# A change to a kernel

A Trainium2 kernel in raw Bass. Each change is traced through the code before it is run; then its result is given, and at the end why.

## The inputs

The reference program's inputs, by name, type and shape:

~~~text
x: float32 [8, 256, 512]
ctx_2048: float32 [8, 256, 512]
mask_Bx1x2048_fk1: float32 [8, 1, 512]
L0_attn_Wq: float32 [512, 512]
L0_attn_Wk: float32 [512, 512]
L0_attn_Wv: float32 [512, 512]
L0_attn_Wu: float32 [512, 512]
L0_attn_Wo: float32 [512, 512]
L0_xattn_Wq: float32 [256, 256]
L0_xattn_bq: float32 [256]
L0_xattn_Wk: float32 [256, 256]
L0_xattn_bk: float32 [256]
L0_xattn_Wv: float32 [256, 256]
L0_xattn_bv: float32 [256]
L0_ffn_router_weight: float32 [16, 512]
L0_ffn_router_bias: float32 [16]
L0_ffn_gate_up_proj: float32 [16, 512, 1024]
L0_ffn_gate_up_proj_bias: float32 [16, 1024]
L0_ffn_down_proj: float32 [16, 512, 512]
L0_ffn_down_proj_bias: float32 [16, 512]
~~~

## The kernel

This version passes the check below. Parts that the changes do not touch are left out, as marked.

~~~python
import math
from contextlib import ExitStack
import concourse.bass as bass
from concourse import mybir
F32 = mybir.dt.float32
F32R = mybir.dt.float32r
I32 = mybir.dt.int32
U32 = mybir.dt.uint32
ALU = mybir.AluOpType
ACT = mybir.ActivationFunctionType
AX = mybir.AxisListType
P = 128
B, L, D = 8, 256, 512
TOK = B * L
NT = TOK // P
# ... lines 16 to 23 left out
def wait_apart(engine, registers, constant, *waits):
    values = []
    for (_, value), register in zip(waits, registers):
        if not isinstance(value, int):
# ... lines 28 to 62 left out
def attention(nc, A, S, x, R, V, stage, ident, consts2_loaded, in_loaded):
    H, DH, C, T = 16, 16, 2 * P, D
    NC, NG = T // P, 4
# ... lines 66 to 70 left out
    RING, SLOTS, PARTS = 3, 3, 2
    DV = 32
    INV_SCALE = DV ** -0.5
    GROUPS, TPG = 4, 4
    GT = TPG * P
    WQ, WK, WV, WU, WO = range(5)
    LAST = GROUPS - 1
    with ExitStack() as ctx:
# ... lines 79 to 91 left out
        w_split = [stack[:, WQ], stack[:, WK], stack[:, WV], w_u[:], w_o[:]]
# ... lines 93 to 99 left out
        u_sb = sb("u_sb", [P, TPG, D])
        kv_mask = sb("kv_mask", [P, P])
        kv_sb = sb("kv_sb", [P, KC, P])
        o_pair = sb("o_pair", [P, 2, D])
        o_sq, o_norm = o_pair[:, 0], o_pair[:, 1]
        o_ss = sb("o_ss", [P, H])
        o_rn = sb("o_rn", [P, H])
        o_sb = sb("o_sb", [P, D])
        oT_split = sb("oT_split", [P, 2, KC, P], F32R)
        y_sb = sb("y_sb", [P, D])
        stats = sb("stats", [P, 6])
        mean_var = sb("mean_var", [P, 2])
        rstd = sb("rstd", [P, 1])
        minus_half = sb("minus_half", [P, H])
        w2, bias_qk, bias_v, mask_col, m_rows = (
            V["w2"], V["bias_qk"], V["bias_v"], V["mask_col"], V["m_rows"])
        row_parts, pen_rows, row_max, den = V["row_parts"], V["pen_rows"], V["row_max"], V["den"]
        max_parts, max_rows = V["max_parts"].bitcast(F32R), V["max_rows"][0:32].bitcast(F32R)
        w_qk = sb("w_qk", [P, 2, 2, 2, P])
        full = sb("full", [P, 2, T])
        stats2 = sb("stats2", [P, 2, 6])
        mean_var2 = sb("mean_var2", [P, 2, 2])
        rstd2 = sb("rstd2", [P, 2])
        minus_half2 = sb("minus_half2", [P, 2])
        q_stack, k_stack = stack[:, :, 0], stack[:, :, 1]
        num_sb = late[:, 0].rearrange("p (a b) t -> p a b t", a=2)
        inv_sb, xT_r = late[:, 1, 0:2], late[:, 1, 2:4].rearrange("p a (c t) -> p a c t", c=KC)
        parts = xT_raw.bitcast(F32R).rearrange("p (a b) t -> p a b t", a=2)
        v_stage = k_sb[:].rearrange("p a (b c) -> p a b c", b=2)
        ctx_in = [V["ctx"], v_sb[:]]
        mask_in = [V["mask"]] + [u_sb[:, i] for i in range(3)]
        o_all, inv = o_pair, y_sb[:, 0:H * T // P]
        ps_a = [ctx.enter_context(nc.psum_tensor(f"ps_a{i}", [P, 2, T], F32)) for i in range(2)]
        ps_b = [ctx.enter_context(nc.psum_tensor(f"ps_b{i}", [P, T], F32)) for i in range(RING)]
# ... lines 134 to 140 stand in the diff
            last = isinstance(t, int) and t >= NT - 2
            return (ps_u, ps_kv) if last else (ps_t, ps_w)
        w_loaded = [sem("w_loaded_even"), sem("w_loaded_odd")]
        consts_loaded = sem("consts_loaded")
        w_hi = sem("w_hi")
        w_lo = [sem(f"w_lo{w}") for w in range(5)]
        xT_loaded = sem("xT_loaded")
        xT_hi = sem("xT_hi")
        xT_lo = sem("xT_lo")
        x_loaded = [sem("x_loaded_even"), sem("x_loaded_odd")]
        q_made, q_kept = sem("q_made"), sem("q_kept")
        proj_made = sem("proj_made")
        k_kept, v_kept, u_kept = sem("k_kept"), sem("v_kept"), sem("u_kept")
        kv_made, kv_kept = sem("kv_made"), sem("kv_kept")
        o_made, o_squared, o_summed, o_scale, o_normed, o_gated = (
            sem("o_made"), sem("o_squared"), sem("o_summed"), sem("o_scale"), sem("o_normed"), sem("o_gated"))
        t_made, t_hi, t_lo = sem("t_made"), sem("t_hi"), sem("t_lo")
        y_made, y_added, y_stats, y_moments, y_rstd, x1_made = (
            sem("y_made"), sem("y_added"), sem("y_stats"), sem("y_moments"), sem("y_rstd"), sem("x1_made"))
        half_set, pool_step, clamp = sem("half_set"), sem("pool_step"), sem("clamp")
        w_turned = sem("w_turned")
        row_step, rows_made, rows_stored = sem("row_step"), sem("rows_made"), sem("rows_stored")
        consts_set = sem("consts2_set")
        ctx_loaded = [sem(f"ctx_loaded{i}") for i in range(2)]
        mask_loaded = [sem(f"mask_loaded{i}") for i in range(4)]
        b_made, b_kept = sem("b_made"), sem("b_kept")
        first_step, first_lo = sem("first_step"), sem("first_lo")
        qk_masked, qk_hi, qk_lo = sem("qk_masked"), sem("qk_hi"), sem("qk_lo")
        stack_loaded = [[sem(f"stack_loaded{i}{qk}") for qk in "qk"] for i in range(SLOTS)]
        rows_loaded = [sem(f"rows_loaded{i}") for i in range(SLOTS)]
        a_made = [sem("a_made0"), sem("a_made1")]
        a_kept = [sem("a_kept0"), sem("a_kept1")]
# ... lines 173 to 217 left out
        def _(sp):
# ... lines 219 to 236 left out
            def free_half(b, o):
# ... lines 238 to 241 left out
                if 2 * b + o >= SLOTS:
                    last = 2 * b + o - SLOTS
                    sp.wait_ge(b_made, USE["exp", LEAD * last + LEAD - 1, 3] + 1)
            def load_rows(b, o):
                slot, turn = half_of(b, o)
                free_half(b, o)
                for qk in range(2):
                    stack = (q_stack, k_stack)[qk][:].bitcast(F32)
                    n, rows = ((5, S["rows_q"]), (3 if turn else 7, S["rows_k"]))[qk]
                    for e in range(2):
                        at = 64 * e + 3 * DH
                        sp.dma_start(stack[at:at + n, slot], rows[0:n, b].unsqueeze(1).to_broadcast([n, 4, T])).then_inc(
                            rows_loaded[slot], 16)
            def move_parts(b, i):
                k, o, qk = 4 * b + i, i // 2, i % 2
                slot, _ = half_of(b, o)
# ... lines 258 to 263 left out
                for e in range(2):
                    for block, j in enumerate((0, 1, qk)):
                        at = 64 * e + DH * block
                        sp.dma_start(stack[at:at + DH, slot].rearrange("r p t -> r (p t)"),
                                     parts[64 * e:64 * e + 64, k % PARTS, j].bitcast(F32)).then_inc(
                            stack_loaded[slot][qk], 16)
# ... lines 270 to 301 left out
            load_w(WK)
            sp.dma_start(kv_mask[:], A["kv_mask"]).then_inc(consts_loaded, 16)
            sp.dma_start(ident[:], A["ident"]).then_inc(consts_loaded, 16)
            load_w(WV)
            load_w(WU)
            def load_xT(g):
                sp.wait_ge(xT_lo, TPG * g)
# ... lines 309 to 363 left out
        def _(pool):
            def split(b, i):
# ... lines 366 to 372 left out
                if k >= PARTS:
                    slot, turn = half_of((k - 2) // 4, (k - 2) % 4 // 2)
                    pool.wait_ge(stack_loaded[slot][k % 2], 16 * 6 * (turn + 1))
# ... lines 376 to 417 left out
            def split_x(g, i):
                pool.wait_ge(xT_hi, TPG * g + i + 1)
# ... lines 420 to 422 left out
            for w in (WQ, WV, WO):
# ... lines 424 to 426 left out
            def head_scale(t):
                pool.wait_ge(o_summed, t + 1)
                nc.gpsimd.tensor_tensor(o_rn[:], o_ss[:], minus_half[:], ALU.pow).then_inc(o_scale, 1)
            def gate(t, slot):
                pool.wait_ge(o_normed, t + 1)
                pool.wait_ge(u_kept, t + 1)
                if not (isinstance(t, int) and t < 1):
                    pool.wait_ge(t_made, t)
                nc.gpsimd.tensor_tensor(o_sb[:], o_norm, u_sb[:, slot], ALU.mult).then_inc(o_gated, 1)
            def token_rstd(t):
                pool.wait_ge(y_moments, t + 1)
                nc.gpsimd.tensor_tensor(rstd[:], mean_var[:, 1:2], minus_half[:, 0:1], ALU.pow).then_inc(y_rstd, 1)
            def load_x(t, slot):
                if not (isinstance(t, int) and t < 2):
                    pool.wait_ge(y_added, t - 1)
                pool.dma_start(x_tok[:, slot], A["x"][bass.ds(t * P, P), :]).then_inc(x_loaded[slot], 16)
            def group(g, first, last):
                t = TPG * g
                if first:
                    load_x(0, 0)
                    load_x(1, 1)
                else:
                    head_scale(t - 1)
                    gate(t - 1, 3)
                    token_rstd(t - 2)
                    load_x(t, 0)
                    token_rstd(t - 1)
                    load_x(t + 1, 1)
                if not last:
                    split_x(g + 1, 0)
                    split_x(g + 1, 1)
# ... lines 458 to 473 stand in the diff
                group(g, False, False)
            group(GROUPS - 1, False, True)
            head_scale(NT - 1)
            gate(NT - 1, 3)
            pool.wait_ge(proj_made, 3 * NT)
            nc.gpsimd.memset(v_aug, 1.0).then_inc(consts_set, 1)
            pool.wait_ge(consts_set, 2)
            fill_v(0, 0)
            token_rstd(NT - 2)
            fill_v(0, 1)
            token_rstd(NT - 1)
            split(1, 0)
            split(1, 1)
            for b in range(B):
                if b >= 2:
                    normalize(b - 2)
                if b + 1 < B:
                    split(b + 1, 2)
                    split(b + 1, 3)
                    fill_v(b + 1, 0)
                    fill_v(b + 1, 1)
                if b >= 1:
                    finish_heads(b - 1)
                if b + 2 < B:
                    split(b + 2, 0)
                    split(b + 2, 1)
            normalize(B - 2)
            finish_heads(B - 1)
            normalize(B - 1)
        @block.scalar
        def _(act):
# ... lines 505 to 516 left out
            def keep_v(b, c):
                if b >= 1:
                    act.wait_ge(v_filled, NC * (b - 1) + 2 * (c // 2) + 2)
                src = bank("v", b, c)
                nc.scalar.activation(v_stage[:, c // 2, c % 2], src[:, 0:C], ACT.Copy).then_inc(b_kept, 1)
# ... lines 522 to 526 left out
            def load_max(G):
                act.wait_ge(b_kept, USE["max", G] + 1)
                slot, _ = half_of(G // NG, G % NG // 2)
                pairs = slice(2 * (G % 2), 2 * (G % 2) + 2)
                for e in range(2):
                    row = 64 * e + ROWS_A
                    act.dma_start(q_stack[row:row + 2, slot, pairs].bitcast(F32).rearrange("r p t -> r (p t)"),
# ... lines 534 to 555 left out
            def split_w(w):
                act.wait_ge(w_loaded[w % 2], 16 * (w // 2 + 1))
                nc.scalar.activation(w_split[w][:, 0], w_raw[:, w % 2], ACT.Copy).then_inc(w_hi, 1)
            def split_x(g, i, first=False):
                act.wait_ge(xT_loaded, 16 * g + 16)
                if not first:
                    act.wait_ge(proj_made, 3 * (TPG * (g - 1) + i + 1))
                cols = slice(i * P, i * P + P)
                nc.scalar.activation(xT_split[:, 0, :, cols], xT_raw[:, :, cols], ACT.Copy).then_inc(xT_hi, 1)
            def q_block(g, m):
                act.wait_ge(q_made, KC * g + m + 1)
                nc.scalar.activation(qT[:, m], q_banks[m][:], ACT.Relu, scale=INV_SCALE).then_inc(q_kept, 1)
            def keep_k(t, slot):
                act.wait_ge(proj_made, 3 * t + 1)
                nc.scalar.activation(k_sb[:, slot % 2], ps_k[:], ACT.Relu, scale=INV_SCALE).then_inc(k_kept, 1)
            def keep_u(t, slot):
                act.wait_ge(proj_made, 3 * t + 3)
                nc.scalar.activation(u_sb[:, slot], ps_u[:], ACT.Silu).then_inc(u_kept, 1)
            def square(t, o_bank):
                act.wait_ge(o_made, t + 1)
                if not (isinstance(t, int) and t < 1):
                    act.wait_ge(o_summed, t)
                nc.scalar.activation(o_sq, o_bank[:], ACT.Square).then_inc(o_squared, 1)
            def keep_oT(t):
                act.wait_ge(t_made, t + 1)
                if not (isinstance(t, int) and t < 1):
                    act.wait_ge(y_made, t)
                nc.scalar.activation(oT_split[:, 0], out_banks(t)[0].rearrange("p (c t) -> p c t", c=KC),
                                     ACT.Copy).then_inc(t_hi, 1)
            def group(g, first, last):
                t = TPG * g
                if not first:
# ... lines 588 to 599 stand in the diff
                        for h in range(2):
                            keep_qk(0, i, h)
                if first:
                    split_w(WO)
                keep_k(t, 0)
                keep_u(t, 0)
                if not last:
                    split_x(g + 1, 0)
                keep_k(t + 1, 1)
# ... lines 609 to 626 stand in the diff
                split_x(0, i, True)
            for w in (WK, WV, WU):
                split_w(w)
            group(0, True, False)
            with act.Fori(1, GROUPS - 1) as g:
                group(g, False, False)
            group(GROUPS - 1, False, True)
            keep_qk(0, 2, 0)
            square(NT - 1, ps_u)
            keep_qk(0, 2, 1)
            keep_qk(0, 3, 0)
            keep_qk(0, 3, 1)
            keep_oT(NT - 2)
            for c in range(NC):
                keep_v(0, c)
            keep_oT(NT - 1)
            for h in range(2):
                keep_qk(1, 0, h)
            keep_max(0)
            load_max(0)
            for h in range(2):
                keep_qk(1, 1, h)
            act.wait_ge(rows_stored, 16 * 6)
            for n in range(N):
                b, s = n // STEPS, n % STEPS
                exps(n, 0)
                if s % NC == 1 and n > NC:
                    keep_o(n // NC - 1)
                if s % NC == 1 and n // NC + 1 < NG * B:
                    keep_max(n // NC + 1)
                exps(n, 1)
                if s % NC == 1 and n // NC + 1 < NG * B:
# ... lines 659 to 663 left out
                if s in (6, 7, 10, 11) and b + 1 < B:
                    keep_v(b + 1, (6, 7, 10, 11).index(s))
# ... lines 666 to 676 left out
        def _(dve):
# ... lines 678 to 698 left out
            def reduces(k):
                G = k // NC
                out = row_max[:, G % 2].rearrange("p (e i c) -> p e i c", e=2, i=2)
                for i in range(2):
                    dve.wait_ge(a_made[i], k + 1)
                    nc.vector.tensor_reduce(out[:, :, i, k % NC], ps_a[i][:], AX.X, ALU.max, negate=True).then_inc(
                        a_kept[i], 1)
                if k % NC == NC - 1:
                    for i in range(2):
                        dve.wait_ge(a_kept[i], k + 1)
                    if G >= 2:
                        dve.wait_ge(b_made, USE["max", G - 2] + 1)
                    whole = row_max[:, G % 2].rearrange("p (e x) -> p e x", e=2)
                    cut = max_parts[:, G % 2].rearrange("p (e j x) -> p e j x", e=2, j=2)
                    nc.vector.tensor_copy(cut[:, :, 0], whole).then_inc(max_hi, 1)
                    dve.wait_ge(max_hi, G + 1)
                    nc.vector.tensor_tensor(cut[:, :, 1], whole, cut[:, :, 0].bitcast(F32),
                                            ALU.subtract).then_inc(max_lo, 1)
            def invert(b):
                for i in range(2):
                    dve.wait_ge(o_moved[i], 80 * 2 * (b + 1))
                nc.vector.reciprocal(inv, den[:, b % 2]).then_inc(inv_made, 1)
            def moments(b):
                dve.wait_ge(y2_added, 2 * b + 2)
                for i in range(2):
                    nc.vector.bn_stats(stats2[:, i], num_sb[:, b % 2, i]).then_inc(y2_stats, 1)
                dve.wait_ge(y2_stats, 2 * b + 2)
                for i in range(2):
                    nc.vector.bn_aggr(mean_var2[:, i], stats2[:, i]).then_inc(y2_aggr, 1)
                dve.wait_ge(y2_aggr, 2 * b + 2)
                nc.vector.tensor_scalar(mean_var2[:, :, 1], mean_var2[:, :, 1], LN_EPS, None, ALU.add).then_inc(
                    y2_moments, 1)
            held = spare_registers(dve, "held1", 1)
            def keep_v(t, slot):
                dve.wait_ge(proj_made, 3 * t + 2)
                nc.vector.tensor_copy(v_sb[:, slot % 2], ps_v[:]).then_inc(v_kept, 1)
            def keep_kv(b):
                dve.wait_ge(kv_made, b + 1)
                if not (isinstance(b, int) and b < 1):
                    dve.wait_ge(o_made, 2 * b)
# ... lines 739 to 745 stand in the diff
                nc.vector.tensor_reduce(o_ss[:], o_sq.rearrange("p (h d) -> p h d", h=H), AX.X,
# ... lines 747 to 754 stand in the diff
                nc.vector.tensor_tensor(o_norm.rearrange("p (h d) -> p h d", h=H),
                                        o_bank[:].rearrange("p (h d) -> p h d", h=H),
                                        o_rn[:].unsqueeze(2).to_broadcast([P, H, DV]),
                                        ALU.mult).then_inc(o_normed, 1)
            def keep_oT(t):
# ... lines 760 to 768 stand in the diff
                dve.wait_ge(y_added, t + 1)
                nc.vector.bn_stats(stats[:], y_sb[:]).then_inc(y_stats, 1)
                wait_apart(dve, held, (half_set, 1), (y_stats, 3 * t + 1))
                nc.vector.bn_aggr(mean_var[:], stats[:]).then_inc(y_stats, 1)
# ... lines 773 to 780 stand in the diff
                                        ALU.subtract, ALU.mult).then_inc(y_stats, 1)
# ... lines 782 to 811 stand in the diff
                nc.vector.tensor_tensor(xT_split[:, 1, :, cols], xT_raw[:, :, cols],
                                        xT_split[:, 0, :, cols].bitcast(F32), ALU.subtract).then_inc(xT_lo, 1)
            for w in (WK, WU):
                dve.wait_ge(w_hi, w + 1)
                nc.vector.tensor_tensor(w_split[w][:, 1], w_raw[:, w % 2], w_split[w][:, 0].bitcast(F32),
                                        ALU.subtract).then_inc(w_lo[w], 1)
            dve.wait_ge(consts_loaded, 32)
            dve.wait_ge(half_set, 1)
            group(0, True)
            dve.wait_ge(consts2_loaded, 16 * CONST_DMAS)
            for qk in range(2):
                for c in range(2):
                    for o in range(2):
                        nc.vector.tensor_copy(w_qk[:, qk, c, o].rearrange("r (e d p) -> r e d p", e=2, d=DH),
                                              w2[:, qk, c, o * P:(o + 1) * P].rearrange("r (p e d) -> r e d p", p=4, e=2))\
                            .then_inc(w_turned, 1)
            make_rows()
            with dve.Fori(1, LAST) as g:
# ... lines 830 to 845 stand in the diff
                if n + LEAD < N:
                    reduces(n + LEAD)
                if s == 1 and b >= 2:
                    moments(b - 2)
                if s == 7 and b >= 1:
                    invert(b - 1)
            moments(B - 2)
            invert(B - 1)
            moments(B - 1)
            dve.wait_ge(R["loaded"], 80)
            dve.wait_ge(b_kept, len(USE))
            nc.vector.tensor_tensor(R["logits"][:], R["logits"][:], R["b"][:].unsqueeze(1).to_broadcast([P, NT, E_]),
                                    ALU.add).then_inc(logits_kept, 1)
            dve.wait_ge(logits_kept, 1)
        @block.tensor
        def _(pe):
            def bank(*use):
                at = USE[use]
                if at < 2:
                    pe.wait_ge(q_kept, KC * LAST + at + 1)
                elif at < EARLY:
                    pe.wait_ge(b_kept, at - 1)
                else:
                    pe.wait_ge(b_kept, max(EARLY, at - RING + 1))
                if at in (4, 5):
                    pe.wait_ge((k_kept, v_kept)[at - 4], NT)
                if at == EARLY + RING - 1:
                    pe.wait_ge(t_lo, NT)
                return ring_bank(at)
            def project_qk(b, i, h):
                qk, o = i % 2, i // 2
# ... lines 877 to 892 left out
            def scores_max(k, i):
                b, g, c = k // STEPS, k % STEPS // NC, k % NC
                slot, turn = half_of(b, g // 2)
                p = 2 * (g % 2) + i
                if g % 2 == 0 and c == 0 and i == 0:
                    pe.wait_ge(rows_loaded[slot], 64 * (turn + 1))
                    for qk in range(2):
                        pe.wait_ge(stack_loaded[slot][qk], 16 * 6 * (turn + 1))
                if k > 0:
                    pe.wait_ge(a_kept[i], k)
                for e in range(2):
                    rows = slice(64 * e, 64 * e + ROWS_A)
                    mm = nc.tensor.matmul(ps_a[i][:, e], q_stack[rows, slot, p, c * P:(c + 1) * P],
                                          k_stack[rows, slot, p, :], start=True, stop=True)
                mm.then_inc(a_made[i], 1)
            def scores(n, i):
                b, g, c = n // STEPS, n % STEPS // NC, n % NC
                slot, _ = half_of(b, g // 2)
# ... lines 911 to 915 left out
                for e, out in enumerate((first, second)):
                    rows = slice(64 * e, 64 * e + ROWS_B)
                    nc.tensor.matmul(out[:], k_stack[rows, slot, p, c * P:(c + 1) * P], q_stack[rows, slot, p, :],
# ... lines 919 to 922 left out
                nc.tensor.transpose(out[0:32, 0:P], max_parts[:, G % 2].bitcast(F32), ident[:]).then_inc(b_made, 1)
            def values(n):
                b, g, c = n // STEPS, n % STEPS // NC, n % NC
                pe.wait_ge(b_kept, USE["exp", n, 3] + 1)
                if g == 0:
                    pe.wait_ge(v_filled, NC * b + c + 1)
                if c == 0 and n > 0:
                    pe.wait_ge(o_kept, n // NC)
                for h in range(4):
                    mm = nc.tensor.matmul(ps_pv[32 * h:32 * h + 32, :], v_aug[:, b % 2, c, 4 * g + h, :],
                                          probs[:, n % 3, h], start=(c == 0), stop=(c == NC - 1))
                mm.then_inc(pv_made, 1)
            def turn_x2(t):
                pe.wait_ge(x2_made, t + 1)
                out = bank("turn", t)
                for c in range(KC):
                    mm = nc.tensor.transpose(out[:, c * P:(c + 1) * P], x[:, t, c * P:(c + 1) * P], ident[:])
                mm.then_inc(b_made, 1)
            def logits(b):
                if b == 0:
                    pe.wait_ge(R["loaded"], 80)
                out = bank("logits", b)
                pe.wait_ge(b_kept, USE["turn", 2 * b + 1] + 1)
                for i in range(2):
                    for c in range(KC):
                        mm = nc.tensor.matmul(out[:, i * E_:(i + 1) * E_], xT_r[:, i, c], R["w"][:, c, :],
                                              start=(c == 0), stop=(c == KC - 1))
                mm.then_inc(b_made, 1)
            def q_block(g, m, first):
                if first and m == 0:
                    pe.wait_ge(w_hi, WQ + 1)
# ... lines 954 to 960 stand in the diff
                        pe.wait_ge(xT_lo, TPG * g + TPG)
                    if first and m == 0 and wi:
                        pe.wait_ge(w_lo[WQ], 1)
                    for c in range(KC):
                        mm = nc.tensor.matmul(q_banks[m][:], w_split[WQ][:, wi, c, m * P:(m + 1) * P],
                                              xT_split[:, xi, c, :], start=(n == 0), stop=(n == 3 * KC - 1))
                        n += 1
                mm.then_inc(q_made, 1)
            def project(g, i, w, first):
                t = TPG * g + i
                if first and i == 0:
                    pe.wait_ge(w_lo[w], 1)
                if w == WK:
                    pe.wait_ge(q_kept, KC * g + 1) if i == 0 else pe.wait_ge(k_kept, t)
                elif w == WV:
                    pe.wait_ge(q_kept, KC * g + 2) if i == 0 else pe.wait_ge(v_kept, t)
                else:
                    pe.wait_ge(q_kept, KC * g + 3) if i == 0 else pe.wait_ge(u_kept, t)
                if g is LAST and i == 0 and w == WK:
                    pe.wait_ge(b_kept, USE["qk", 0, 1, 0] + 1)
                if g is LAST and i == 0 and w == WV:
                    pe.wait_ge(b_kept, USE["qk", 0, 1, 1] + 1)
                out = {WK: ps_k, WV: ps_v, WU: ps_u}[w]
                n = 0
                for wi, xi in SPLITS:
                    for c in range(KC):
                        mm = nc.tensor.matmul(out[:], xT_split[:, xi, c, i * P:(i + 1) * P],
                                              w_split[w][:, wi, c, :], start=(n == 0), stop=(n == 3 * KC - 1))
                        n += 1
                mm.then_inc(proj_made, 1)
            def kv(b):
                pe.wait_ge(k_kept, 2 * b + 2)
                pe.wait_ge(v_kept, 2 * b + 2)
                if not (isinstance(b, int) and b < 1):
                    pe.wait_ge(kv_kept, b)
                for c in range(KC):
                    for i in range(2):
                        mm = nc.tensor.matmul(ps_kv[:, c * P:(c + 1) * P], k_sb[:, i, c * P:(c + 1) * P],
                                              v_sb[:, i, c * P:(c + 1) * P], start=(i == 0), stop=(i == 1))
                mm.then_inc(kv_made, 1)
            def attend(g, i, o_bank, first):
                t = TPG * g + i
# ... lines 1003 to 1008 stand in the diff
                elif i == 3 and g is LAST:
                    pe.wait_ge(u_kept, NT)
                elif i == 3:
                    pe.wait_ge(o_normed, t - 1)
                elif i == 0 and not first:
                    pe.wait_ge(o_normed, t - 1)
                for c in range(KC):
                    mm = nc.tensor.matmul(o_bank[:, c * P:(c + 1) * P], qT[:, c, i * P:(i + 1) * P],
                                          kv_sb[:, c, :], start=True, stop=True)
                mm.then_inc(o_made, 1)
            def transpose_o(t):
                pe.wait_ge(o_gated, t + 1)
                if isinstance(t, int) and t == NT - 2:
                    pe.wait_ge(o_normed, NT)
                if isinstance(t, int) and t < 1:
                    pe.wait_ge(consts_loaded, 32)
                else:
                    pe.wait_ge(t_lo, t)
                for c in range(KC):
                    mm = nc.tensor.transpose(out_banks(t)[0][:, c * P:(c + 1) * P], o_sb[:, c * P:(c + 1) * P], ident[:])
                mm.then_inc(t_made, 1)
            def project_out(t):
                pe.wait_ge(t_lo, t + 1)
                if isinstance(t, int) and t < 1:
                    pe.wait_ge(w_lo[WO], 1)
                else:
                    pe.wait_ge(y_added, t)
                n = 0
                for wi, oi in SPLITS:
                    for c in range(KC):
                        mm = nc.tensor.matmul(out_banks(t)[1], oT_split[:, oi, c, :], w_split[WO][:, wi, c, :],
                                              start=(n == 0), stop=(n == 3 * KC - 1))
                        n += 1
                mm.then_inc(y_made, 1)
            def group(g, first, last=False):
# ... lines 1044 to 1063 stand in the diff
                project(g, 1, WV, first)
                project(g, 1, WU, first)
                kv(2 * g)
                project(g, 2, WK, first)
                attend(g, 0, ps_o, first)
# ... lines 1069 to 1081 stand in the diff
            group(0, True)
            with pe.Fori(1, LAST) as g:
                group(g, False)
            pe.wait_ge(w_turned, 8)
            pe.wait_ge(in_loaded, 32)
            group(LAST, False, True)
            pe.wait_ge(y_added, NT - 2)
            scores_max(0, 0)
            scores_max(0, 1)
            for h in range(2):
                project_qk(0, 2, h)
            scores_max(1, 0)
            scores_max(1, 1)
            for h in range(2):
                project_qk(0, 3, h)
            transpose_o(NT - 2)
            project_v(0, 0)
            project_v(0, 1)
            scores_max(2, 0)
            scores_max(2, 1)
            project_v(0, 2)
            project_v(0, 3)
            project_out(NT - 2)
            transpose_o(NT - 1)
            scores_max(3, 0)
            scores_max(3, 1)
            for h in range(2):
                project_qk(1, 0, h)
            turn_max(0)
            scores_max(4, 0)
            scores_max(4, 1)
            project_out(NT - 1)
# ... lines 1114 to 1147 left out
TILES = (TOK * K_TOP + E_ * (P - 1)) // P
# ... lines 1149 to 1155 left out
        "before": sb("before", [P, P]), "iota_p": sb("iota_p", [P, 1]), "iota_f": sb("iota_f", [P, P]),
# ... lines 1157 to 1163 left out
def route(nc, A, S, x, G, W, R):
    NP = NT * K_TOP
    with ExitStack() as ctx:
# ... lines 1167 to 1170 left out
        before, iota_p, iota_f, logits = R["before"], R["iota_p"], R["iota_f"], R["logits"]
# ... lines 1172 to 1182 left out
        through = sb("through", [P, E_, NT])
# ... lines 1184 to 1189 left out
        slot = sb("slot", [P, NP])
# ... lines 1191 to 1248 left out
        def _(dve):
# ... lines 1250 to 1257 left out
            for t in range(NT):
                last = nc.vector.max(top[:, t], logits[:, t])
            chain(last)
            for t in range(NT):
                last = nc.vector.max_index(top_i[:, t], top[:, t], logits[:, t])
            nc.vector.tensor_tensor(gap[:], top[:, :, 0:K_TOP], top[:, :, 0:1].to_broadcast([P, NT, K_TOP]),
                                    ALU.subtract).then_inc(gap_made, 1)
            chain(last)
# ... lines 1266 to 1296 left out
            chain(nc.vector.tensor_reduce(slot[:], picked[:], AX.X, ALU.add))
            chain(nc.vector.tensor_copy(slot_i[:], slot[:]))
# ... lines 1299 to 1375 left out
def split_hi(nc, act, W, e, slot, k):
    dst = W["split"][:, bass.ds(slot, 1), k, 0].squeeze(1)
    act.wait_ge(W["loaded"][k], 16 * KC * e + 16 * KC)
    nc.scalar.activation(dst, W["raw"][:, k], ACT.Copy).then_inc(W["hi"], 1)
def split_lo(nc, pool, W, e, slot, k, chunks, wait=None):
    if 0 in chunks:
        (wait or pool.wait_ge)(W["hi"], 3 * e + k + 1)
    for c in chunks:
        hi, lo = (W["split"][:, bass.ds(slot, 1), k, part, c].squeeze(1) for part in range(2))
        nc.gpsimd.tensor_tensor(lo, W["raw"][:, k, c], hi, ALU.subtract).then_inc(W["lo"], 1)
def experts(nc, A, S, x, G, W):
# ... lines 1387 to 1389 left out
    with ExitStack() as ctx:
# ... lines 1391 to 1407 left out
        ps_g, ps_u, ps_x, ps_h, ps_y = bank("ps_g"), bank("ps_u2"), bank("ps_x"), bank("ps_h"), bank("ps_y")
# ... lines 1409 to 1431 left out
        def is_at(i, n):
            return isinstance(i, int) and i == n
        def below(i, n):
            return isinstance(i, int) and i < n
        def pick(table, i):
            return table[:, i:i + 1] if isinstance(i, int) else table[:, bass.ds(i, 1)]
# ... lines 1438 to 1440 left out
        def _(sp):
            for e in range(2, E_):
                load_weights(sp, A, W, e)
                last = sp.value_load(G["last_tile"][:, e - 2:e - 1], min_val=0, max_val=TILES - 1)
                sp.wait_ge(y_ready, last + 1)
                load_biases(sp, A, W, e, e % 2)
        @block.gpsimd
        def _(pool):
# ... lines 1449 to 1475 left out
            def body(i, j):
                if not (isinstance(i, int) and i >= TILES - 3):
# ... lines 1478 to 1491 left out
        def _(act):
# ... lines 1493 to 1521 left out
            def body(i, j):
                if not (isinstance(i, int) and i >= TILES - 3):
# ... lines 1524 to 1533 left out
                if not (isinstance(i, int) and i >= TILES - 2):
# ... lines 1535 to 1545 left out
        def _(dve):
# ... lines 1547 to 1564 left out
            def body(i, j):
# ... lines 1566 to 1573 left out
                nc.vector.tensor_tensor(ps_u[:], ps_u[:], b(UP), ALU.add).then_inc(u_biased, 1)
                dve.wait_ge(u_biased, i + 1)
                nc.vector.tensor_scalar(ps_u[:], ps_u[:], LIMIT, -LIMIT, ALU.min, ALU.max).then_inc(u_cut, 1)
# ... lines 1577 to 1580 left out
                nc.vector.scalar_tensor_tensor(h[:], ps_u[:], 1.0, glu[:], ALU.add, ALU.mult).then_inc(h_made, 1)
                if not is_at(i, 0):
                    finish(i - 1, (j - 1) % U)
                if not (isinstance(i, int) and i >= TILES - 2):
# ... lines 1585 to 1590 left out
        def _(pe):
# ... lines 1592 to 1624 left out
            def body(i, j):
# ... lines 1626 to 1638 left out
                products(ps_u, xT[:, j % 2], par, UP).then_inc(u_made, 1)
                if not (isinstance(i, int) and i >= TILES - 2):
# ... lines 1641 to 1647 left out
def last_norm(nc, S, out):
    with ExitStack() as ctx:
# ... lines 1650 to 1654 left out
        NG = NT // G4
# ... lines 1656 to 1715 left out
def decoder_layer(nc, A, out):
    S = {name: nc.dram_tensor(f"scratch_{name}", shape, dt).ap() for name, (shape, dt) in SCRATCH.items()}
    with ExitStack() as ctx:
        def sb(name, shape, dt):
            return ctx.enter_context(nc.sbuf_tensor(name, shape, dt))
        G = {
# ... lines 1722 to 1787 left out
~~~

## The check

Each version is built for the chip and then run in the instruction-level simulator with its race detector on. The run must end, and the outputs must be finite and agree with the reference within bounds. A version can fail by a data race, a semaphore race, a deadlock, NaN or inf, wrong values, a read of memory that it has not written, or a refusal by the build. The simulator fills memory that was never written with NaN and refuses most reads of bytes that still belong to an earlier tile.

## Change 1, to the kernel above

~~~diff
--- before.py
+++ after.py
@@ -134,7 +134,7 @@
         ps_pv = ctx.enter_context(nc.psum_tensor("ps_pv", [P, T], F32))
         ps_q0, ps_o, ps_t, ps_w = ps_a[0][:, 0], ps_a[0][:, 1], ps_a[1][:, 0], ps_a[1][:, 1]
         ps_k, ps_v, ps_u, ps_kv = ps_b[0][:], ps_b[1][:], ps_b[2][:], ps_pv[:]
-        q_banks = [ps_k, ps_v, ps_u, ps_q0]
+        q_banks = [ps_k, ps_v, ps_u, ps_o]
         def is_last(t):
             return isinstance(t, int) and t == NT - 1
         def out_banks(t):
@@ -458,16 +458,16 @@
                 head_scale(t)
                 gate(t, 0)
                 head_scale(t + 1)
+                gate(t + 1, 1)
                 if not last:
                     split_x(g + 1, 2)
-                gate(t + 1, 1)
                 token_rstd(t)
                 load_x(t + 2, 0)
-                token_rstd(t + 1)
-                load_x(t + 3, 1)
                 if not last:
                     split_x(g + 1, 3)
+                token_rstd(t + 1)
                 head_scale(t + 2)
+                load_x(t + 3, 1)
                 gate(t + 2, 2)
             group(0, True, False)
             with pool.Fori(1, GROUPS - 1) as g:
@@ -588,12 +588,12 @@
                     square(t - 1, ps_q0)
                 q_block(g, 0)
                 q_block(g, 1)
+                q_block(g, 2)
                 if not first:
                     keep_oT(t - 2)
-                q_block(g, 2)
+                q_block(g, 3)
                 if not first:
                     keep_oT(t - 1)
-                q_block(g, 3)
                 if last:
                     act.wait_ge(consts2_loaded, 16 * CONST_DMAS)
                     for i in range(2):
@@ -609,18 +609,18 @@
                 keep_u(t + 1, 1)
                 if not last:
                     split_x(g + 1, 1)
+                keep_k(t + 2, 2)
                 square(t, ps_o)
-                keep_k(t + 2, 2)
                 square(t + 1, ps_q0)
                 keep_u(t + 2, 2)
                 if not last:
                     split_x(g + 1, 2)
+                keep_k(t + 3, 3)
                 keep_oT(t)
-                keep_k(t + 3, 3)
                 keep_oT(t + 1)
+                keep_u(t + 3, 3)
                 if not last:
                     split_x(g + 1, 3)
-                keep_u(t + 3, 3)
                 square(t + 2, ps_kv if last else ps_o)
             split_w(WQ)
             for i in range(TPG):
@@ -739,7 +739,7 @@
                 nc.vector.tensor_tensor(kv_sb[:], ps_kv[:].rearrange("p (c v) -> p c v", c=KC),
                                         kv_mask[:].unsqueeze(1).to_broadcast([P, KC, P]),
                                         ALU.mult).then_inc(kv_kept, 1)
-            def norm(t, o_bank, meanwhile=None):
+            def head_squares(t):
                 dve.wait_ge(o_squared, t + 1)
                 if not (isinstance(t, int) and t < 1):
                     dve.wait_ge(o_scale, t)
@@ -747,8 +747,7 @@
                                         ALU.add).then_inc(clamp, 1)
                 dve.wait_ge(clamp, t + 1)
                 nc.vector.tensor_scalar(o_ss[:], o_ss[:], 1.0 / DV, 1e-24, ALU.mult, ALU.max).then_inc(o_summed, 1)
-                if meanwhile is not None:
-                    reduces(meanwhile)
+            def norm(t, o_bank):
                 dve.wait_ge(o_scale, t + 1)
                 if not (isinstance(t, int) and t < 1):
                     dve.wait_ge(o_gated, t)
@@ -760,9 +759,9 @@
                 dve.wait_ge(t_hi, t + 1)
                 nc.vector.tensor_tensor(oT_split[:, 1], out_banks(t)[0].rearrange("p (c t) -> p c t", c=KC),
                                         oT_split[:, 0].bitcast(F32), ALU.subtract).then_inc(t_lo, 1)
-            def layernorm(t, slot, meanwhile=None):
+            def add_rows(t, slot):
                 dve.wait_ge(y_made, t + 1)
-                if is_last(t):
+                if not (isinstance(t, int) and t < 1):
                     dve.wait_ge(y_stats, 3 * t)
                 dve.wait_ge(x_loaded[slot], 8 * (t - slot) + 16)
                 nc.vector.tensor_tensor(y_sb[:], out_banks(t)[1], x_tok[:, slot], ALU.add).then_inc(y_added, 1)
@@ -773,8 +772,7 @@
                 dve.wait_ge(y_stats, 3 * t + 2)
                 nc.vector.tensor_scalar(mean_var[:, 1:2], mean_var[:, 1:2], LN_EPS, None,
                                         ALU.add).then_inc(y_moments, 1)
-                if meanwhile is not None:
-                    reduces(meanwhile)
+            def layernorm(t):
                 dve.wait_ge(y_rstd, t + 1)
                 nc.vector.tensor_scalar(x[:, bass.ds(t, 1), :].squeeze(1) if not isinstance(t, int) else x[:, t, :],
                                         y_sb[:], mean_var[:, 0:1], rstd[:, 0:1],
@@ -782,30 +780,37 @@
             def group(g, first, last=False):
                 t = TPG * g
                 if not first:
+                    head_squares(t - 1)
                     norm(t - 1, ps_q0)
                     keep_oT(t - 2)
-                    layernorm(t - 2, 0)
+                    add_rows(t - 2, 0)
                     keep_oT(t - 1)
-                    layernorm(t - 1, 1)
+                    layernorm(t - 2)
+                    add_rows(t - 1, 1)
+                    layernorm(t - 1)
                 if last:
                     split_first(0)
                     split_first(1)
                 keep_v(t, 0)
                 keep_v(t + 1, 1)
                 keep_kv(2 * g)
+                head_squares(t)
+                keep_v(t + 2, 2)
                 norm(t, ps_o)
-                keep_v(t + 2, 2)
+                head_squares(t + 1)
                 norm(t + 1, ps_q0)
                 keep_oT(t)
-                layernorm(t, 0)
                 keep_v(t + 3, 3)
+                add_rows(t, 0)
                 keep_oT(t + 1)
+                layernorm(t)
                 keep_kv(2 * g + 1)
-                layernorm(t + 1, 1)
+                add_rows(t + 1, 1)
+                head_squares(t + 2)
+                layernorm(t + 1)
                 if last:
-                    norm(t + 2, ps_kv, 0)
-                else:
-                    norm(t + 2, ps_o)
+                    reduces(0)
+                norm(t + 2, ps_kv if last else ps_o)
             for i in range(TPG):
                 dve.wait_ge(xT_hi, i + 1)
                 cols = slice(i * P, i * P + P)
@@ -830,16 +835,22 @@
                 group(g, False)
             dve.wait_ge(in_loaded, 32)
             group(LAST, False, True)
-            norm(NT - 1, ps_u, 1)
+            head_squares(NT - 1)
+            reduces(1)
+            norm(NT - 1, ps_u)
             keep_oT(NT - 2)
             reduces(2)
             split_first(2)
             split_first(3)
             reduces(3)
             keep_oT(NT - 1)
-            layernorm(NT - 2, 0, 4)
+            add_rows(NT - 2, 0)
+            reduces(4)
+            layernorm(NT - 2)
             reduces(5)
-            layernorm(NT - 1, 1, 6)
+            add_rows(NT - 1, 1)
+            reduces(6)
+            layernorm(NT - 1)
             reduces(7)
             for n in range(N):
                 b, s = n // STEPS, n % STEPS
@@ -954,7 +965,7 @@
                 if m == 0:
                     pe.wait_ge(xT_hi, TPG * g + TPG)
                 if not first:
-                    pe.wait_ge([k_kept, v_kept, u_kept, o_normed][m], TPG * g)
+                    pe.wait_ge([k_kept, v_kept, u_kept, o_normed][m], TPG * g if m < 3 else TPG * g - 1)
                 n = 0
                 for wi, xi in SPLITS:
                     if m == 0 and xi:
@@ -1003,6 +1014,8 @@
                 if i == 0:
                     pe.wait_ge(q_kept, KC * g + 4)
                     pe.wait_ge(kv_kept, 2 * g + 1)
+                if i == 1 and not first:
+                    pe.wait_ge(o_normed, t - 1)
                 if i == 2:
                     pe.wait_ge(kv_kept, 2 * g + 2)
                     pe.wait_ge(o_normed, t - 1)
@@ -1044,20 +1057,20 @@
                 t = TPG * g
                 q_block(g, 0, first)
                 q_block(g, 1, first)
+                q_block(g, 2, first)
                 if not first:
                     transpose_o(t - 2)
-                q_block(g, 2, first)
+                q_block(g, 3, first)
                 if not first:
                     project_out(t - 2)
                     transpose_o(t - 1)
-                q_block(g, 3, first)
-                if not first:
-                    project_out(t - 1)
                 if last:
                     for i in range(2):
                         for h in range(2):
                             project_qk(0, i, h)
                 project(g, 0, WK, first)
+                if not first:
+                    project_out(t - 1)
                 project(g, 0, WV, first)
                 project(g, 0, WU, first)
                 project(g, 1, WK, first)
@@ -1069,13 +1082,13 @@
                 attend(g, 1, ps_q0, first)
                 project(g, 2, WV, first)
                 project(g, 2, WU, first)
+                project(g, 3, WK, first)
                 transpose_o(t)
-                project(g, 3, WK, first)
+                project(g, 3, WV, first)
                 project_out(t)
-                project(g, 3, WV, first)
                 transpose_o(t + 1)
+                project(g, 3, WU, first)
                 kv(2 * g + 1)
-                project(g, 3, WU, first)
                 project_out(t + 1)
                 attend(g, 2, ps_kv if last else ps_o, first)
                 attend(g, 3, ps_u if last else ps_q0, first)
~~~

### Trace

**Step 1. The hunks.**
- `q_banks[3]` moves from `ps_q0` to `ps_o` (both are banks of `ps_a[0]`).
- Pool group body: `gate(t+1)` moves before `split_x(g+1,2)`, `split_x(g+1,3)` before `token_rstd(t+1)`, and `load_x(t+3)` after `head_scale(t+2)`.
- ACT: `q_block` 2 and 3 are earlier relative to `keep_oT`; `keep_k` precedes `square`/`keep_oT`; `keep_u(t+3)` precedes `split_x(g+1,3)`.
- DVE: `norm` is cut into `head_squares`+`norm` and `layernorm` into `add_rows`+`layernorm`; `y_stats >= 3*t` now applies to all t >= 1. Group order is reshuffled and the tail rewritten with explicit `reduces`.
- PE: `q_block` 3 waits `o_normed >= 4g-1`; `attend` i=1 gains `o_normed >= t-1`; `transpose_o`, `project_out` and `kv` are reordered.

**Step 2. Is `ps_o` free when q block 3 writes it?** For g=1 the last use is `attend(0,2,ps_o)`, token 2. `square(2)` reads it, then `norm(2)` raises `o_normed` to 3. The new wait is 4·1−1 = 3. `norm(2)` follows `o_scale`, `o_summed` and `o_squared`, so the ACT read is over too. For g=3 the value is 11, after `norm(10)`. Then `attend(g,0,ps_o)` waits `q_kept, KC*g + 4`, which is ACT's read of block 3. For g=0 nothing precedes it.

**Step 3. Is `ps_q0` still protected?** Block 3 used to carry `o_normed >= 4g`. The reader of token 4g−1 is `norm(t - 1, ps_q0)`. The next writer is now `attend(g,1)`, with t=4g+1, so the added `o_normed >= t-1` is 4g. For g=1 that is 4, reached by `norm(3)`. The new `if` stands before `if i == 2`, so the `elif` chain is intact: i=3 still waits 4g+2, i=2 waits 4g+1.

**Step 4. Split of `norm`: can `o_ss`, `o_rn`, `o_norm` or `o_sq` be overwritten early?** DVE order in a group is hs(t−1), n(t−1), …, hs(t), n(t), hs(t+1), n(t+1), …, hs(t+2), n(t+2): strict alternation. `o_ss` waits `o_scale >= t`. Pool rewrites `o_rn` in `head_scale(t)` only after `gate(t-1)`, which waits `o_normed >= t`, so the reader is done. `o_norm` waits `o_gated >= t`. `square` waits `o_summed >= t` before writing `o_sq`.

**Step 5. Split of `layernorm`.** The orders are add(t−2), ln(t−2), add(t−1), ln(t−1), then add(t), ln(t), add(t+1), ln(t+1). Each add waits `y_stats >= 3t`: token 1 waits 3, given by bn_stats, bn_aggr and the final subtract/multiply of token 0. That covers `y_sb`, `stats` and `mean_var`. `rstd` is rewritten only after `y_moments >= t+2`, which follows ln(t). At t=15 the wait is 45, after ln(14). The race question here is answered by the widened wait itself.

**Step 6. Deadlock in a middle group, g=1, t=4.** PE runs q0, q1, q2 with `k_kept`, `v_kept`, `u_kept` at 4, all from group 0. `transpose_o(2)` needs `gate(2)`, hence `norm(2)`: done. ACT does `square(3)`, q0–q2, `keep_oT(2)`, q3. PE q3 needs only `norm(2)`. `project_out(2)` needs DVE `keep_oT(2)`, behind `norm(3)`, fed by `square(3)` and Pool `head_scale(3)`. `transpose_o(3)` needs `gate(3)`. `project(1,0,WK)` needs q_kept 5. `project_out(3)` needs `t_lo` 4: DVE passes `add_rows(2)` (`y_made` 3) and reaches `keep_oT(3)`. `layernorm(2)` needs Pool `token_rstd(2)`, after `gate(3)`; `load_x(4)` needs `y_added` 3. All advance.

**Step 7. The second half.** `project(1,3,WK)` needs `k_kept` 7 from `keep_k(6)`, now ahead of `square(4)`. `transpose_o(4)` needs `gate(4)`: `square(4)`, hs(4), `keep_v(6)` (its projection is issued earlier), `norm(4)`. `project_out(4)` needs DVE `keep_oT(4)` behind `norm(5)`. ACT reaches its own `keep_oT(4)` after `split_x(2,2)` (`proj_made` 21) and `keep_k(7)` (22), both issued before `transpose_o(4)`. `kv(3)` needs `v_kept` 8, before `add_rows(4)` on DVE. `attend(1,2)` needs `kv_kept` 4, behind `layernorm(4)`, whose `token_rstd(4)` follows Pool `split_x(2,2)`. `layernorm(5)` needs `token_rstd(5)`, behind `load_x(6)` (`y_added` 5) and `split_x(2,3)` (ACT after `keep_u(7)`). `head_scale(6)` needs hs(6), which DVE places before `layernorm(5)`. `load_x(7)` needs `y_added` 6. No cycle.

**Step 8. Did a moved PE block take an ordering with it?** `kv(2g+1)` now follows the last WU projection, so `proj_made` 3·NT no longer covers `kv(7)`. Printed users: `split_x` writes `xT_split`, which `kv` does not read. The Pool memset of `v_aug` follows `gate(15)`, whose `o_normed` 16 implies `attend(3,3)`, later than `kv(7)` on PE. The SP loads into `v_sb` and `u_sb` are left out.
- `k_sb` and `v_sb`: `keep_k(t+2)` and `keep_v(t+2)` wait on projections issued after `kv(2g)`, and TensorE matmuls complete in program order, as the Trainium skill's TensorE page states. Next-group keeps likewise follow `kv(2g+1)`.
- `u_sb`: slots 2 and 3 are rewritten after projections that follow `transpose_o(t-2)` and `transpose_o(t-1)`, hence after their gates.

**Step 9. Last group.** `project_out(11)` now follows `project_qk(0,0..1)` and `project(3,0,WK)`, which waits for `b_kept` of ("qk",0,1,0). Does ACT `keep_qk(0,1,0)` wait on DVE `split_first(0)`? That stands behind `layernorm(11)`, hence `project_out(11)`, so such a wait would close a cycle. The body of `keep_qk` is left out; `full` and `parts` each have two entries, which fits blocks 0 and 1 not reusing each other's space. The printed lines show no such edge: ACT reaches `keep_qk` after `keep_oT(11)`, whose `t_made` 12 and `y_made` 11 come earlier on PE.

**Step 10. Tail.** `reduces(0)` still follows hs(14) and precedes `norm(14)`. `scores_max(0,·)` waits `y_added` 14, which comes after `norm(13)`, `keep_oT(13)` and the read of `ps_w` on DVE. `square(15)` depends on `keep_qk(0,2,0)`, fed by PE after `scores_max(0,1)`. `reduces(1)`, `norm(15)`, add(14), `reduces(4)`, ln(14) keep the old sequence. `add_rows(14)` waits 42, given by ln(13).

**Step 11. Weighing.** Every printed reuse is ordered and no printed cycle exists. The riskiest new access is q block 3 into `ps_o`, closed by `TPG * g if m < 3 else TPG * g - 1`, with `ps_q0` closed by the new `attend` wait. The leftover risk is in unseen lines: a deadlock through `keep_qk`, ranked above a race through an SP load. The forecast is a pass.

Verdict before the run: it passes the check (chance of passing: 80 in 100).

### Result

The version passed the check. It also gave the right result on a Trainium2 chip.

## Why change 1 passed

A near version failed with a data race:

~~~text
RaceCondition: Single-core race (core 0)
WRITE(y_sb) without proper synchronization with prior op READ(y_sb) which is DVE instruction #24, but this WRITE is only synchronized with DVE instructions through #23.
Prior Instruction I-3513 : DVE TensorScalarPtr wait:S[y_rstd]>=1 out=[dt.float32@x_keep_set:[[8192, 128], [1, 512]]] in=[dt.float32@y_sb_set:[[512, 128], [1, 512]], dt.float32@mean_var_set:[[2, 128], [1, 1]], dt.float32@rstd_set:[[1, 128], [1, 1]]] op0=AluOpType.subtract reverse0=False op1=AluOpType.mult reverse1=False apply_transpose=False is_tensor_scalar_addr=False is_scalar_tensor_tensor=False is_tensor_tensor_scan=False negate_second_output=False  update:S[y_stats]++1
[cut]
~~~

From that version to this one:

~~~diff
--- before.py
+++ after.py
@@ -762,5 +762,5 @@
             def add_rows(t, slot):
                 dve.wait_ge(y_made, t + 1)
-                if is_last(t):
+                if not (isinstance(t, int) and t < 1):
                     dve.wait_ge(y_stats, 3 * t)
                 dve.wait_ge(x_loaded[slot], 8 * (t - slot) + 16)
~~~

The place where it could most easily have broken is `y_sb`. `layernorm(t)` reads it and `add_rows(t+1)`, also on DVE, writes it again.

In the starting kernel most tokens were ordered indirectly. `keep_oT(t+1)` followed `layernorm(t)` on DVE and raised `t_lo`. `project_out(t+1)` waits on `t_lo`, and DVE then waits on `y_made`. Only the tail put `keep_oT(NT - 1)` ahead of the layernorm of token 14, hence `if is_last(t)`.

The change puts `keep_oT(t + 1)` before `layernorm(t)`, and `keep_oT(t - 1)` before `layernorm(t - 2)`, inside the groups as well. There `y_made` no longer covers the read. The widened condition `if not (isinstance(t, int) and t < 1)` with `dve.wait_ge(y_stats, 3 * t)` restores the order, since each token raises `y_stats` three times, the last time in the layernorm's final instruction.

The near version differs only in keeping `if is_last(t)`. Its message shows the prior read with `wait:S[y_rstd]>=1`, which is token 0's layernorm, and a `y_sb` write synchronized only through instruction #23. The writer's id is cut; it is likely `add_rows(1)`.

The deciding rule, from the message, is that DVE program order alone does not count as ordering this write after the read. The near version on a chip is not run.

The trace in hindsight. Step 5 decided it: the widened `y_stats` wait orders `y_sb`, with 3 for token 1, 42 for token 14 and 45 for token 15. It did not say why the narrower wait had been enough before.

Step 3 has one false phrase: "i=3 still waits 4g+2". In the last group that branch is `pe.wait_ge(u_kept, NT)`; 4g+2 holds in the other groups. The bank there is `ps_u`, so the conclusion stands.

Step 9 rested on the left-out `keep_qk`, and step 8 left the SP loads into `v_sb` and `u_sb` open. The simulator pass shows no deadlock or race there in simulation; the chip run separately gave the right result.

To carry over. When a reordering moves an instruction whose semaphore formed an indirect path between two uses of one buffer on the same engine, rebuild that path for each token and check that an explicit wait replaces it where it is lost.
